# A change to a kernel

A Trainium2 kernel in raw Bass. Each change is traced through the code before it is run; then its result is given, and at the end why.

## The inputs

From the reference program:

~~~python
kernel_name = 'mk_dlrm_tower_d1_rec_r8_c48d35'
~~~

The reference program's inputs, by name, type and shape:

~~~text
dense_ctx: float32 [1024, 16]
ids: int32 [1024, 39]
tbl_0: float32 [125000, 16]
tbl_1: float32 [1250, 16]
tbl_2: float32 [1000, 16]
tbl_3: float32 [1250, 16]
tbl_4: float32 [125000, 16]
tbl_5: float32 [12500, 16]
tbl_6: float32 [1250, 16]
tbl_7: float32 [125000, 16]
tbl_8: float32 [1000, 16]
tbl_9: float32 [1250, 16]
tbl_10: float32 [12500, 16]
tbl_11: float32 [1000, 16]
tbl_12: float32 [125000, 16]
tbl_13: float32 [125000, 16]
tbl_14: float32 [1250, 16]
tbl_15: float32 [12500, 16]
tbl_16: float32 [1000, 16]
tbl_17: float32 [125000, 16]
tbl_18: float32 [1250, 16]
tbl_19: float32 [1000, 16]
tbl_20: float32 [12500, 16]
tbl_21: float32 [125000, 16]
tbl_22: float32 [1250, 16]
tbl_23: float32 [1000, 16]
tbl_24: float32 [125000, 16]
tbl_25: float32 [12500, 16]
tbl_26: float32 [1250, 16]
tbl_27: float32 [1250, 16]
tbl_28: float32 [12500, 16]
tbl_29: float32 [12500, 16]
tbl_30: float32 [12500, 16]
tbl_31: float32 [1250, 16]
tbl_32: float32 [1000, 16]
tbl_33: float32 [125000, 16]
tbl_34: float32 [125000, 16]
tbl_35: float32 [125000, 16]
tbl_36: float32 [1250, 16]
tbl_37: float32 [12500, 16]
tbl_38: float32 [125000, 16]
W_top1: float32 [400, 512]
b_top1: float32 [512]
W_top2: float32 [512, 256]
b_top2: float32 [256]
W_top3: float32 [256, 1]
L0_rec_W0: float32 [128, 1521]
L0_rec_b0: float32 [128]
L0_rec_W1: float32 [128, 4992]
L0_rec_b1: float32 [128]
L0_rec_W2: float32 [128, 4992]
L0_rec_b2: float32 [128]
~~~

## The kernel

This version passes the check below.

~~~python
from contextlib import ExitStack
import concourse.bass as bass
from concourse import mybir
F32 = mybir.dt.float32
F32R = mybir.dt.float32r
I32 = mybir.dt.int32
ALU = mybir.AluOpType
ACT = mybir.ActivationFunctionType
AX = mybir.AxisListType
P = 128
B, F, D, H = 1024, 39, 16, 128
N_CIN = 3
DENSE = 16
TOP1, TOP2 = 512, 256
BLOCK_ROWS = 128
BLOCKS = B // BLOCK_ROWS
BLOCK_COLS = BLOCK_ROWS * D
CHUNKS = 4
CHUNK = BLOCK_COLS // CHUNKS
TILES = BLOCK_COLS // P
TPC = TILES // CHUNKS
TILE_ROWS = P // D
COPIES = 3
PAIRS = COPIES * F
UNITS = -(-(F // 2 + 1) // COPIES)
JB = 4
BANKS = -(-F // JB)
T_RING = 5
Z_RING = 4
A_RING = 4
JOIN_AT = (6, 7)
J1 = F + 1
JPAD = 40
ACT_BANKS = (0, 2, 4, 6, 8)
PAIRED = 2
PAIR_AT = 5
FIELDS_OF = [min(JB, F - JB * q) for q in range(BANKS)]
DVE_BANKS = tuple(q for q in range(BANKS) if q not in ACT_BANKS)
DVE_UNITS = sum(FIELDS_OF[q] for q in DVE_BANKS)
GP_ADDS = {2: 6, 3: 8, 4: 10}
GP_STEPS = len(GP_ADDS) + 1
DVE_LOW = tuple(range(1, UNITS, 2))
DIAG_RING = 2 * TPC
ETR = 4
Y_AT = [40, 44, 48, 55] + [BANKS * (s + 2) + 5 for s in range(4, TILES)]
L2_FROM, L2_SLOTS, L2_EACH = 17, 20, 2
SLOTS = TILES * BANKS
CHUNK_SLOTS = TPC * BANKS
STEP = 4
Z_AT, Z_HI_AT, Z_LO_AT, SUM_AT = -4, -1, 0, 9
X0_TURN_AT, X0_T_AT, X1_HI_AT, X1_LO_AT = 3, 5, 34, 35
TURN_AT = [2 * CHUNK_SLOTS + x for x in (20, 23, 26, 29)]
GATHER_FROM, GATHER_STEP = 3 * CHUNK_SLOTS + 1, 3
GATHERS_FIRST = -(-(SLOTS - GATHER_FROM) // GATHER_STEP)
def dve_units_before(q):
    return sum(FIELDS_OF[x] for x in DVE_BANKS if x < q)
def low_part_count(chunk, t):
    return (UNITS // 2 if t in DVE_LOW else UNITS - UNITS // 2) * chunk + t // 2 + 1
def act_banks_before(q):
    return sum(1 for x in ACT_BANKS if x < q)
def cin_tower(nc, ids, dense_t, w0_fwd, w0_rev, w1, w2, b0, b1_rows, b2, ident, mask,
              w_top1, w_top1_dense, b_top1, w_top2, b_top2, w_top3, out, tables):
    with ExitStack() as ctx:
        def sb(name, shape, dt=F32):
            return ctx.enter_context(nc.sbuf_tensor(name, shape, dt))
        def bank(name):
            return ctx.enter_context(nc.psum_tensor(name, [P, 512], F32))
        def sem(name):
            return ctx.enter_context(nc.semaphore(name))
        w1_hi = sb("w1_hi", [P, F * H], F32R)
        w1_lo = sb("w1_lo", [P, F * H], F32R)
        w2_sb = sb("w2_sb", [P, F, H])
        w0_hi = sb("w0_hi", [PAIRS, UNITS, H], F32R)
        w0_lo = sb("w0_lo", [PAIRS, UNITS, H], F32R)
        ident_sb = sb("ident_sb", [P, P])
        b0_sb = sb("b0_sb", [P, 1])
        b1_sb = sb("b1_sb", [P, H])
        b2_sb = sb("b2_sb", [P, 1])
        b0_d = sb("b0_d", [P, 1])
        b2_d = sb("b2_d", [P, 1])
        wt1_dense = sb("wt1_dense", [DENSE, TOP1])
        wt3 = sb("wt3", [P, TOP2 // P])
        bt1 = sb("bt1", [P, TOP1 // P])
        bt2 = sb("bt2", [P, TOP2 // P])
        ids_cur = sb("ids_cur", [P, F], I32)
        emb = sb("emb", [P, F * D])
        x0 = sb("x0", [2 * F, BLOCK_COLS])
        x0_copies = sb("x0_copies", [PAIRS, 2, CHUNK])
        x0_shifted = sb("x0_shifted", [PAIRS, A_RING, CHUNK])
        x0_t = sb("x0_t", [P, TILES, JPAD])
        z = sb("z", [PAIRS, Z_RING, CHUNK])
        z_hi = sb("z_hi", [PAIRS, Z_RING, CHUNK], F32R)
        z_lo = sb("z_lo", [PAIRS, Z_RING, CHUNK], F32R)
        x1_hi = sb("x1_hi", [P, BLOCK_COLS], F32R)
        x1_lo = sb("x1_lo", [P, BLOCK_COLS], F32R)
        prod = sb("prod", [P, 2, len(ACT_BANKS), JB * H])
        gp_sum = sb("gp_sum", [P, 2, 2, H])
        dve_sum = sb("dve_sum", [P, 2, 2, H])
        x2 = sb("x2", [P, 4, H])
        x0_diag = sb("x0_diag", [P, DIAG_RING, TILE_ROWS, JPAD])
        y_sb = sb("y_sb", [P, JPAD, BLOCK_ROWS])
        feat = sb("feat", [P, N_CIN, B])
        dense = x0_shifted[0:DENSE, 0:B // CHUNK, :].rearrange("p a n -> p (a n)")
        even = prod[:, 0].rearrange("p a n -> p (a n)")
        wt1 = even[:, 0:N_CIN * TOP1].rearrange("p (n m) -> p n m", n=N_CIN)
        wt2 = even[:, N_CIN * TOP1:N_CIN * TOP1 + TOP1 // P * TOP2].rearrange("p (n m) -> p n m", n=TOP1 // P)
        w2_flat = w2_sb[:, :, :].rearrange("p j h -> p (j h)")
        h1 = w2_flat[:, 0:4 * 512].rearrange("p (m n) -> p m n", m=TOP1 // P)
        h2 = w2_flat[:, 4 * 512:6 * 512].rearrange("p (m n) -> p m n", m=TOP2 // P)
        y_out = w2_flat[0:1, 6 * 512:6 * 512 + B]
        w1_raw = y_sb[:, 0:F, :].rearrange("p j h -> p (j h)")
        raw = prod[:, :, :, :].rearrange("p a b c -> p (a b c)")
        n_w0 = UNITS * H
        w0_fwd_raw = raw[0:PAIRS, 0:n_w0]
        w0_rev_raw = raw[0:PAIRS, n_w0:2 * n_w0]
        ps_t = [bank(f"ps_t{i}") for i in range(T_RING)]
        ps_turn = bank("ps_turn")
        ps_x1 = bank("ps_x1")
        ps_y = bank("ps_y")
        consts_in = sem("consts_in")
        mask_in = sem("mask_in")
        w0_in = sem("w0_in")
        w1_in = sem("w1_in")
        w2_in = sem("w2_in")
        top_in = sem("top_in")
        ids_in = sem("ids_in")
        emb_in = sem("emb_in")
        out_done = sem("out_done")
        w0_folded = sem("w0_folded")
        w0_split = sem("w0_split")
        w1_hi_set = sem("w1_hi_set")
        w1_split = sem("w1_split")
        bias_scaled = sem("bias_scaled")
        emb_turned = sem("emb_turned")
        x0_set = sem("x0_set")
        x0_twice = sem("x0_twice")
        copies_in = [sem(f"copies_in{i}") for i in range(2)]
        shifted_in = [sem(f"shifted_in{i}") for i in range(A_RING)]
        x0_turned = sem("x0_turned")
        x0_t_set = sem("x0_t_set")
        z_set = sem("z_set")
        z_hi_set = sem("z_hi_set")
        z_lo_gp = sem("z_lo_gp")
        z_lo_dve = sem("z_lo_dve")
        z_used = sem("z_used")
        x1_hi_set = sem("x1_hi_set")
        x1_done = sem("x1_done")
        bank_done = sem("bank_done")
        dve_steps = sem("dve_steps")
        act_scaled = sem("act_scaled")
        pairs_added = sem("pairs_added")
        gp_steps = sem("gp_steps")
        joined = sem("joined")
        diag_in = [sem(f"diag_in{i}") for i in range(2)]
        y_done = sem("y_done")
        y_set = sem("y_set")
        l2_done = sem("l2_done")
        l1_feat_set = sem("l1_feat_set")
        l2_feat_set = sem("l2_feat_set")
        feat0_done = sem("feat0_done")
        top_mm = sem("top_mm")
        top_act = sem("top_act")
        block = ctx.enter_context(nc.Block())
        def z_lo_set(t):
            return z_lo_dve if t in DVE_LOW else z_lo_gp
        def ring_before(chunk, t):
            return (chunk, t - Z_RING) if t >= Z_RING else (chunk - 1, t - Z_RING + UNITS)
        def position(s, q):
            return s * BANKS + q
        def layer0_at(p):
            c, u = p // CHUNK_SLOTS + 1, p % CHUNK_SLOTS
            return [(c // CHUNKS, c % CHUNKS, u), ((c + 1) // CHUNKS, (c + 1) % CHUNKS, u - CHUNK_SLOTS)]
        def layer0_first():
            return [x for u in range(-CHUNK_SLOTS, CHUNK_SLOTS) for x in ((0, u), (1, u - CHUNK_SLOTS))]
        @block.sync
        def _(sp):
            sp.dma_start(ids_cur[:, :], ids[0]).then_inc(ids_in, 16)
            sp.dma_start(ident_sb[:, :], ident).then_inc(consts_in, 16)
            for i in range(DIAG_RING):
                sp.dma_start(x0_diag[:, i], mask).then_inc(mask_in, 16)
            sp.dma_start(b0_sb[:, :], b0).then_inc(consts_in, 16)
            sp.dma_start(b1_sb[:, :], b1_rows).then_inc(consts_in, 16)
            sp.dma_start(b2_sb[:, :], b2).then_inc(consts_in, 16)
            sp.dma_start(w0_fwd_raw, w0_fwd).then_inc(w0_in, 16)
            sp.dma_start(w0_rev_raw, w0_rev).then_inc(w0_in, 16)
            sp.dma_start(w1_raw, w1).then_inc(w1_in, 16)
            sp.dma_start(w2_sb[:, :, :], w2).then_inc(w2_in, 16)
            for t, d in ((wt1_dense[:, :], w_top1_dense), (bt1[:, :], b_top1), (bt2[:, :], b_top2),
                         (wt3[:, :], w_top3)):
                sp.dma_start(t, d).then_inc(top_in, 16)
            def next_ids(k):
                sp.wait_ge(emb_in, 16 * F * k)
                src = ids[k] if isinstance(k, int) else ids[bass.ds(k, 1)].rearrange("a p f -> (a p) f")
                sp.dma_start(ids_cur[:, :], src).then_inc(ids_in, 16)
            def diagonal(k, c):
                chunk = CHUNKS * k + c
                sp.wait_ge(x0_t_set, chunk + 1)
                sp.nop(nofuse=True)
                if not (isinstance(chunk, int) and chunk < 2):
                    sp.wait_ge(y_done, TPC * (chunk - 1))
                for r in range(TILE_ROWS):
                    rows = slice(D * r, D * r + D)
                    sp.dma_start(x0_diag[rows, TPC * (c % 2):TPC * (c % 2 + 1), r, 0:F],
                                 x0_t[rows, TPC * c:TPC * (c + 1), 0:F]).then_inc(diag_in[c % 2], 16)
            def shift(k, c, t):
                n = UNITS * (CHUNKS * k + c) + t
                place = (UNITS * c + t) % A_RING
                if not (isinstance(n, int) and n < A_RING):
                    sp.wait_ge(z_set, n - A_RING + 1)
                for g in range(COPIES):
                    by = min(COPIES * t + g, F // 2)
                    sp.dma_start(x0_shifted[F * g:F * (g + 1), place, :],
                                 x0[by:by + F, CHUNK * c:CHUNK * (c + 1)]).then_inc(shifted_in[place], 16)
            def chunk_inputs(k, c):
                chunk = CHUNKS * k + c
                if c == 0:
                    sp.wait_ge(x0_set, ETR * (k + 1))
                    sp.dma_start(x0[F:2 * F, :], x0[0:F, :]).then_inc(x0_twice, 16)
                if not (isinstance(chunk, int) and chunk < 2):
                    sp.wait_ge(x0_turned, chunk - 1)
                    sp.nop(nofuse=True)
                    sp.wait_ge(z_set, UNITS * (chunk - 1))
                for g in range(COPIES):
                    sp.dma_start(x0_copies[F * g:F * (g + 1), c % 2, :],
                                 x0[0:F, CHUNK * c:CHUNK * (c + 1)]).then_inc(copies_in[c % 2], 16)
                if c == 0:
                    sp.wait_ge(x0_twice, 16 * (k + 1))
                    sp.nop(nofuse=True)
                for t in range(UNITS):
                    shift(k, c, t)
                diagonal(k, c)
            next_ids(1)
            sp.wait_ge(mask_in, 16 * DIAG_RING)
            for c in range(CHUNKS):
                chunk_inputs(0, c)
            next_ids(2)
            chunk_inputs(1, 0)
            with sp.Fori(1, BLOCKS - 2) as k:
                for c in range(1, CHUNKS):
                    chunk_inputs(k, c)
                next_ids(k + 2)
                chunk_inputs(k + 1, 0)
            for c in range(1, CHUNKS):
                chunk_inputs(BLOCKS - 2, c)
            for c in range(CHUNKS):
                chunk_inputs(BLOCKS - 1, c)
            sp.wait_ge(z_set, UNITS * CHUNKS * BLOCKS)
            sp.dma_start(dense, dense_t).then_inc(top_in, 16)
            sp.wait_ge(gp_steps, GP_STEPS * (TILES * BLOCKS - 1))
            sp.dma_start(wt1, w_top1).then_inc(top_in, 16)
            sp.dma_start(wt2, w_top2).then_inc(top_in, 16)
            sp.wait_ge(top_act, 2 * 7)
            sp.dma_start(out.rearrange("b a -> a b"), y_out[:, :]).then_inc(out_done, 16)
            sp.wait_ge(out_done, 16)
        @block.gpsimd
        def _(gp):
            def gather(f):
                gp.indirect_dma_start(emb[:, D * f:D * f + D], None, tables[f],
                                      bass.IndirectOffsetOnAxis(ap=ids_cur[:, f:f + 1], axis=0)).then_inc(emb_in, 16)
            def layer0(k, c, u):
                t, r = divmod(u - Z_LO_AT, STEP)
                if r == 0 and 0 <= t < UNITS and t not in DVE_LOW:
                    n = (k * CHUNKS + c) * UNITS + t
                    b = (c * UNITS + t) % Z_RING
                    gp.wait_ge(z_hi_set, n + 1)
                    if not (isinstance(n, int) and n < Z_RING):
                        gp.wait_ge(z_used, n - Z_RING + 1)
                    gp.tensor_tensor(z_lo[:, b, :], z[:, b, :], z_hi[:, b, :].bitcast(F32),
                                     ALU.subtract).then_inc(z_lo_gp, 1)
            def add(k, s, n, early):
                g = TILES * k + s
                pair = prod[:, s % 2]
                x = list(GP_ADDS).index(n)
                if x > 0:
                    gp.wait_ge(gp_steps, GP_STEPS * g + x)
                if n == PAIRED:
                    gp.wait_ge(pairs_added, g + 1)
                else:
                    gp.wait_ge(act_scaled, len(ACT_BANKS) * g + n + 1)
                gp.tensor_tensor(pair[:, 0, :], pair[:, 0, :], pair[:, n, :], ALU.add).then_inc(gp_steps, 1)
                if x == len(GP_ADDS) - 1:
                    gp.wait_ge(gp_steps, GP_STEPS * g + x + 1)
                    if not (early and s < 2):
                        gp.wait_ge(joined, 2 * (g - 1))
                    gp.tensor_tensor(gp_sum[:, s % 2].rearrange("p a h -> p (a h)"), pair[:, 0, 0:2 * H],
                                     pair[:, 0, 2 * H:4 * H], ALU.add).then_inc(gp_steps, 1)
            def block_of(k, first, prepares, gathers):
                for p in range(SLOTS):
                    s, q = divmod(p, BANKS)
                    for n, at in GP_ADDS.items():
                        if q == at % BANKS and not (first and p < at):
                            add(k, s - at // BANKS, n, first)
                    for ahead, c, u in layer0_at(p):
                        if ahead == 0 or prepares:
                            layer0(k + ahead, c, u)
                    f, r = divmod(p - GATHER_FROM, GATHER_STEP)
                    if gathers and r == 0 and f >= 0:
                        if f == 0:
                            gp.wait_ge(emb_turned, ETR * (k + 2))
                            gp.wait_ge(ids_in, 16 * (k + 3))
                            gp.nop(nofuse=True)
                        gather(f)
                    f, r = divmod(p, GATHER_STEP)
                    if prepares and r == 0 and f + GATHERS_FIRST < F:
                        if f == 0:
                            gp.nop(nofuse=True)
                        gather(f + GATHERS_FIRST)
            gp.wait_ge(ids_in, 16)
            for f in range(F):
                gather(f)
            for c, u in layer0_first():
                layer0(0, c, u)
            gp.wait_ge(emb_turned, ETR)
            gp.wait_ge(ids_in, 16 * 2)
            for f in range(GATHERS_FIRST):
                gather(f)
            block_of(0, True, True, True)
            with gp.Fori(1, BLOCKS - 2) as k:
                block_of(k, False, True, True)
            block_of(BLOCKS - 2, False, True, False)
            block_of(BLOCKS - 1, False, False, False)
            for n, at in GP_ADDS.items():
                if at >= BANKS:
                    add(BLOCKS - 1, TILES - 1, n, False)
        @block.scalar
        def _(act):
            def turned(k, r):
                if r == 0 and not (isinstance(k, int) and k == 0):
                    act.wait_ge(copies_in[1], 16 * COPIES * (CHUNKS // 2) * k)
                    for place in range(A_RING):
                        act.wait_ge(shifted_in[place], 16 * COPIES * (UNITS * CHUNKS // A_RING) * k)
                act.wait_ge(emb_turned, ETR * k + r + 1)
                act.activation(
                    x0[0:F, :].rearrange("p (b d) -> p d b", d=D)[:, 4 * r:4 * r + 4, :],
                    ps_turn[0:F, :].rearrange("p (d b) -> p d b", d=4), ACT.Copy).then_inc(x0_set, 1)
            def layer0(k, c, u):
                chunk = CHUNKS * k + c
                cols = slice(c * CHUNK, (c + 1) * CHUNK)
                known = isinstance(chunk, int)
                if u == X0_T_AT:
                    act.wait_ge(x0_turned, chunk + 1)
                    if not (known and chunk < CHUNKS):
                        act.wait_ge(dve_steps, DVE_UNITS * TPC * (chunk - CHUNKS + 1))
                        act.wait_ge(diag_in[c % 2], 16 * TILE_ROWS * (2 * k + c // 2 - 1))
                    act.activation(
                        x0_t[:, TPC * c:TPC * (c + 1), 0:F],
                        ps_turn[:, :].rearrange("p (t j) -> p t j", t=TPC)[:, :, 0:F],
                        ACT.Copy).then_inc(x0_t_set, 1)
                t, r = divmod(u - Z_HI_AT, STEP)
                if r == 0 and 0 <= t < UNITS:
                    n = UNITS * chunk + t
                    b = (c * UNITS + t) % Z_RING
                    act.wait_ge(z_set, n + 1)
                    if not (known and n < Z_RING):
                        act.wait_ge(z_used, n - Z_RING + 1)
                        was, tw = ring_before(chunk, t)
                        act.wait_ge(z_lo_set(tw), low_part_count(was, tw))
                    act.activation(z_hi[:, b, :], z[:, b, :], ACT.Copy).then_inc(z_hi_set, 1)
                if u == X1_HI_AT:
                    act.wait_ge(z_used, UNITS * (chunk + 1))
                    if not (known and chunk < CHUNKS):
                        act.wait_ge(bank_done, BANKS * TPC * (chunk - CHUNKS + 1))
                    act.activation(x1_hi[:, cols], ps_x1[:, :], ACT.Identity,
                                   bias=b0_sb[:, 0:1]).then_inc(x1_hi_set, 1)
            def store_y(k, s):
                act.wait_ge(y_done, TILES * k + s + 1)
                act.activation(y_sb[:, :, TILE_ROWS * s:TILE_ROWS * (s + 1)],
                               ps_y[:, 0:TILE_ROWS * JPAD].rearrange("p (b j) -> p j b", j=JPAD),
                               ACT.Copy).then_inc(y_set, 1)
            def cin_features(k):
                act.wait_ge(l2_done, k + 1)
                act.activation(feat[:, 1, bass.ds(BLOCK_ROWS * k, BLOCK_ROWS)], y_sb[:, F, :],
                               ACT.Copy).then_inc(l1_feat_set, 1)
                act.activation(feat[:, 2, bass.ds(BLOCK_ROWS * k, BLOCK_ROWS)], ps_y[:, 0:BLOCK_ROWS],
                               ACT.Identity, bias=b2_d[:, 0:1]).then_inc(l2_feat_set, 1)
            def block_of(k, first, prepares):
                for p in range(SLOTS):
                    s, q = divmod(p, BANKS)
                    g = TILES * k + s
                    if q in ACT_BANKS:
                        n = ACT_BANKS.index(q)
                        if n == 0 and (s >= 2 or not first):
                            act.wait_ge(gp_steps, GP_STEPS * (g - 1))
                        act.wait_ge(bank_done, BANKS * g + q + 1)
                        for x in range(JB):
                            j = JB * q + x
                            ins = act.activation(prod[:, s % 2, n, H * x:H * (x + 1)],
                                                 ps_t[(BANKS * s + q) % T_RING][:, H * x:H * (x + 1)],
                                                 ACT.Copy, scale=x0_t[:, s, j:j + 1])
                        ins.then_inc(act_scaled, 1)
                    if p - 1 + SLOTS in Y_AT and not first:
                        store_y(k - 1, Y_AT.index(p - 1 + SLOTS))
                    if p == L2_FROM + L2_SLOTS and not first:
                        cin_features(k - 1)
                    if p - 1 in Y_AT:
                        if p - 1 == Y_AT[0] and not first:
                            act.wait_ge(l1_feat_set, k)
                        store_y(k, Y_AT.index(p - 1))
                    for ahead, c, u in layer0_at(p):
                        if ahead == 0 or prepares:
                            layer0(k + ahead, c, u)
                    if prepares and p - 2 in TURN_AT:
                        turned(k + 1, TURN_AT.index(p - 2))
            act.wait_ge(w0_in, 16 * 2)
            act.wait_ge(w0_folded, 1)
            act.activation(w0_hi[:, :, :].rearrange("p t h -> p (t h)"), w0_fwd_raw, ACT.Copy).then_inc(w0_split, 1)
            act.wait_ge(consts_in, 16 * 4)
            act.activation(b0_d[:, :], b0_sb[:, :], ACT.Copy, scale=float(D)).then_inc(bias_scaled, 1)
            act.activation(b2_d[:, :], b2_sb[:, :], ACT.Copy, scale=float(D)).then_inc(bias_scaled, 1)
            act.wait_ge(w1_in, 16)
            act.activation(w1_hi[:, :], w1_raw, ACT.Copy).then_inc(w1_hi_set, 1)
            act.wait_ge(bias_scaled, 2)
            for r in range(ETR):
                turned(0, r)
            for c, u in layer0_first():
                layer0(0, c, u)
            act.wait_ge(w1_split, 1)
            act.wait_ge(w0_split, 2)
            block_of(0, True, True)
            with act.Fori(1, BLOCKS - 1) as k:
                block_of(k, False, True)
            block_of(BLOCKS - 1, False, False)
            for s in range(TILES):
                if Y_AT[s] >= SLOTS:
                    store_y(BLOCKS - 1, s)
            cin_features(BLOCKS - 1)
            for half in range(2):
                for m in range(TOP1 // P):
                    act.wait_ge(top_mm, 7 * half + m + 1)
                    if m == 0 and half == 1:
                        act.wait_ge(top_mm, 6)
                    act.activation(h1[:, m, :], ps_t[m][:, :], ACT.Relu, bias=bt1[:, m:m + 1]).then_inc(top_act, 1)
                for m in range(TOP2 // P):
                    act.wait_ge(top_mm, 7 * half + 5 + m)
                    act.activation(h2[:, m, :], (ps_turn, ps_x1)[m][:, :], ACT.Relu,
                                   bias=bt2[:, m:m + 1]).then_inc(top_act, 1)
                act.wait_ge(top_mm, 7 * half + 7)
                act.activation(y_out[:, 512 * half:512 * half + 512], ps_y[0:1, :], ACT.Copy).then_inc(top_act, 1)
        @block.vector
        def _(dve):
            def layer0(k, c, u):
                chunk = CHUNKS * k + c
                cols = slice(c * CHUNK, (c + 1) * CHUNK)
                known = isinstance(chunk, int)
                t, r = divmod(u - Z_AT, STEP)
                if r == 0 and 0 <= t < UNITS:
                    n = UNITS * chunk + t
                    b = (c * UNITS + t) % Z_RING
                    if t == 0:
                        dve.wait_ge(copies_in[c % 2], 16 * COPIES * (2 * k + c // 2 + 1))
                    if not (known and n < Z_RING):
                        was, tw = ring_before(chunk, t)
                        dve.wait_ge(z_lo_set(tw), low_part_count(was, tw))
                    place = (UNITS * c + t) % A_RING
                    fills = UNITS * CHUNKS // A_RING * k + (UNITS * c + t) // A_RING + 1
                    dve.wait_ge(shifted_in[place], 16 * COPIES * fills)
                    dve.tensor_tensor(z[:, b, :], x0_shifted[:, place, :], x0_copies[:, c % 2, :],
                                      ALU.mult).then_inc(z_set, 1)
                t, r = divmod(u - Z_LO_AT, STEP)
                if r == 0 and t in DVE_LOW:
                    n = UNITS * chunk + t
                    b = (c * UNITS + t) % Z_RING
                    dve.wait_ge(z_hi_set, n + 1)
                    if not (known and n < Z_RING):
                        dve.wait_ge(z_used, n - Z_RING + 1)
                    dve.tensor_tensor(z_lo[:, b, :], z[:, b, :], z_hi[:, b, :].bitcast(F32),
                                      ALU.subtract).then_inc(z_lo_dve, 1)
                if u == X1_LO_AT:
                    dve.wait_ge(x1_hi_set, chunk + 1)
                    dve.scalar_tensor_tensor(x1_lo[:, cols], ps_x1[:, :], b0_sb[:, 0:1], x1_hi[:, cols].bitcast(F32),
                                             ALU.add, ALU.subtract).then_inc(x1_done, 1)
                    dve.tensor_reduce(feat[:, 0, bass.ds(BLOCK_ROWS * k + CHUNK // D * c, CHUNK // D)],
                                      ps_x1[:, :].rearrange("p (b d) -> p b d", d=D), AX.X,
                                      ALU.add).then_inc(x1_done, 1)
            def join(k, s, step, early):
                g = TILES * k + s
                mine = dve_sum[:, s % 2].rearrange("p a h -> p (a h)")
                if step == 0:
                    dve.wait_ge(gp_steps, GP_STEPS * (g + 1))
                    dve.wait_ge(dve_steps, DVE_UNITS * (g + 1))
                    dve.tensor_tensor(mine, mine, gp_sum[:, s % 2].rearrange("p a h -> p (a h)"),
                                      ALU.add).then_inc(joined, 1)
                else:
                    dve.wait_ge(joined, 2 * g + 1)
                    if not early:
                        dve.wait_ge(y_done, g - 3)
                    dve.tensor_tensor(x2[:, s % 4, :], dve_sum[:, s % 2, 0, :], dve_sum[:, s % 2, 1, :],
                                      ALU.add).then_inc(joined, 1)
            def block_of(k, first, prepares):
                for p in range(SLOTS):
                    s, q = divmod(p, BANKS)
                    g = TILES * k + s
                    if q in DVE_BANKS:
                        if q == DVE_BANKS[0] and s % TPC == 0:
                            dve.wait_ge(x0_t_set, CHUNKS * k + s // TPC + 1)
                        for x in range(FIELDS_OF[q]):
                            n = dve_units_before(q) + x
                            j = JB * q + x
                            mine = dve_sum[:, s % 2, n % 2, :]
                            t_j = ps_t[(BANKS * s + q) % T_RING][:, H * x:H * (x + 1)]
                            if n >= 2:
                                dve.wait_ge(dve_steps, DVE_UNITS * g + n - 1)
                            elif n == 0 and (s >= 2 or not first):
                                dve.wait_ge(joined, 2 * (g - 1))
                            if x == 0:
                                dve.wait_ge(bank_done, BANKS * g + q + 1)
                            if n == 1:
                                dve.tensor_scalar(mine, t_j, x0_t[:, s, j:j + 1], None, ALU.mult).then_inc(dve_steps, 1)
                            else:
                                dve.scalar_tensor_tensor(mine, t_j, x0_t[:, s, j:j + 1], b1_sb[:, :] if n == 0 else mine,
                                                         ALU.mult, ALU.add).then_inc(dve_steps, 1)
                    if q == PAIR_AT:
                        dve.wait_ge(act_scaled, len(ACT_BANKS) * g + PAIRED + 1)
                        dve.tensor_tensor(prod[:, s % 2, PAIRED, :], prod[:, s % 2, PAIRED, :], prod[:, s % 2, PAIRED - 1, :],
                                          ALU.add).then_inc(pairs_added, 1)
                    if q in JOIN_AT and s > 0:
                        join(k, s - 1, JOIN_AT.index(q), first and s - 1 < 4)
                    if q in JOIN_AT and s == 0 and not first:
                        join(k - 1, TILES - 1, JOIN_AT.index(q), False)
                    for ahead, c, u in layer0_at(p):
                        if ahead == 0 or prepares:
                            layer0(k + ahead, c, u)
            dve.wait_ge(w0_in, 16 * 2)
            dve.tensor_tensor(w0_fwd_raw, w0_fwd_raw, w0_rev_raw, ALU.add).then_inc(w0_folded, 1)
            dve.wait_ge(w0_split, 1)
            dve.tensor_tensor(w0_lo[:, :, :].rearrange("p t h -> p (t h)"), w0_fwd_raw,
                              w0_hi[:, :, :].rearrange("p t h -> p (t h)").bitcast(F32),
                              ALU.subtract).then_inc(w0_split, 1)
            dve.wait_ge(w1_hi_set, 1)
            dve.tensor_tensor(w1_lo[:, :], w1_raw, w1_hi[:, :].bitcast(F32), ALU.subtract).then_inc(w1_split, 1)
            dve.wait_ge(consts_in, 16 * 4)
            for c, u in layer0_first():
                layer0(0, c, u)
            block_of(0, True, True)
            with dve.Fori(1, BLOCKS - 1) as k:
                block_of(k, False, True)
            block_of(BLOCKS - 1, False, False)
            join(BLOCKS - 1, TILES - 1, 0, False)
            join(BLOCKS - 1, TILES - 1, 1, False)
            dve.wait_ge(x1_done, 2 * CHUNKS * BLOCKS)
            dve.wait_ge(bias_scaled, 2)
            dve.tensor_scalar(feat[:, 0, :], feat[:, 0, :], b0_d[:, 0:1], None, ALU.add).then_inc(feat0_done, 1)
        @block.tensor
        def _(pe):
            def turn(k, r):
                if r == 0:
                    if not (isinstance(k, int) and k == 0):
                        pe.wait_ge(x0_t_set, CHUNKS * k)
                    pe.wait_ge(emb_in, 16 * F * (k + 1))
                else:
                    pe.wait_ge(x0_set, ETR * k + r)
                pe.nop(nofuse=True)
                for x in range(4):
                    ins = pe.transpose(ps_turn[0:F, BLOCK_ROWS * x:BLOCK_ROWS * (x + 1)],
                                       emb[:, :].rearrange("p (j d) -> p d j", d=D)[:, 4 * r + x, :],
                                       ident_sb[:, :])
                ins.then_inc(emb_turned, 1)
            def layer0(k, c, u):
                chunk = CHUNKS * k + c
                known = isinstance(chunk, int)
                if u == X0_TURN_AT:
                    if c == 0:
                        pe.wait_ge(x0_set, ETR * (k + 1))
                    else:
                        pe.wait_ge(x0_t_set, chunk)
                    pe.wait_ge(copies_in[c % 2], 16 * COPIES * (2 * k + c // 2 + 1))
                    for t in range(TPC):
                        ins = pe.transpose(ps_turn[:, P * t:P * t + PAIRS], x0_copies[:, c % 2, P * t:P * (t + 1)],
                                           ident_sb[0:PAIRS, 0:PAIRS])
                    ins.then_inc(x0_turned, 1)
                t, r = divmod(u - SUM_AT, STEP)
                if r == 0 and 0 <= t < UNITS:
                    n = UNITS * chunk + t
                    b = (c * UNITS + t) % Z_RING
                    if t == 0 and not (known and chunk == 0):
                        pe.wait_ge(x1_done, 2 * chunk)
                    pe.wait_ge(z_lo_set(t), low_part_count(chunk, t))
                    pe.matmul(ps_x1[:, :], w0_hi[:, t, :], z_hi[:, b, :], start=(t == 0), stop=False)
                    pe.matmul(ps_x1[:, :], w0_lo[:, t, :], z_hi[:, b, :], start=False, stop=False)
                    pe.matmul(ps_x1[:, :], w0_hi[:, t, :], z_lo[:, b, :], start=False,
                              stop=(t == UNITS - 1)).then_inc(z_used, 1)
            def sum_over_d(k, s):
                g = TILES * k + s
                c = s // TPC
                if s % TPC == 0:
                    pe.wait_ge(diag_in[c % 2], 16 * TILE_ROWS * (2 * k + c // 2 + 1))
                if s > 0:
                    pe.wait_ge(y_set, g)
                elif not (isinstance(k, int) and k == 0):
                    pe.wait_ge(l2_feat_set, k)
                pe.wait_ge(joined, 2 * (g + 1))
                pe.matmul(ps_y[:, 0:TILE_ROWS * JPAD], x2[:, s % 4, :],
                          x0_diag[:, s % DIAG_RING].rearrange("p b j -> p (b j)"), start=True, stop=True).then_inc(y_done, 1)
            def layer2(k, j):
                if j == 0:
                    pe.wait_ge(y_set, TILES * (k + 1))
                ins = pe.matmul(ps_y[:, 0:BLOCK_ROWS], w2_sb[:, j, :], y_sb[:, j, :], start=(j == 0), stop=(j == F - 1))
                if j == F - 1:
                    ins.then_inc(l2_done, 1)
            def block_of(k, first, prepares):
                for p in range(SLOTS):
                    s, q = divmod(p, BANKS)
                    g = TILES * k + s
                    if q == 0 and s % TPC == 0:
                        pe.wait_ge(x1_done, 2 * (CHUNKS * k + s // TPC) + 1)
                    if not (first and p < T_RING):
                        so, qo = divmod(p - T_RING, BANKS)
                        go = TILES * k + so
                        if qo in ACT_BANKS:
                            pe.wait_ge(act_scaled, len(ACT_BANKS) * go + act_banks_before(qo) + 1)
                        else:
                            pe.wait_ge(dve_steps, DVE_UNITS * go + dve_units_before(qo + 1))
                    w = FIELDS_OF[q] * H
                    ps = ps_t[p % T_RING][:, 0:w]
                    cols = slice(P * s, P * (s + 1))
                    js = slice(JB * H * q, JB * H * q + w)
                    pe.matmul(ps, x1_hi[:, cols], w1_hi[:, js], start=True, stop=False)
                    pe.matmul(ps, x1_hi[:, cols], w1_lo[:, js], start=False, stop=False)
                    pe.matmul(ps, x1_lo[:, cols], w1_hi[:, js], start=False, stop=True).then_inc(bank_done, 1)
                    if p + SLOTS in Y_AT and not first:
                        sum_over_d(k - 1, Y_AT.index(p + SLOTS))
                    if p in Y_AT:
                        sum_over_d(k, Y_AT.index(p))
                    if not first and L2_FROM <= p < L2_FROM + L2_SLOTS:
                        for j in range(L2_EACH * (p - L2_FROM), min(F, L2_EACH * (p - L2_FROM + 1))):
                            layer2(k - 1, j)
                    for ahead, c, u in layer0_at(p):
                        if ahead == 0 or prepares:
                            layer0(k + ahead, c, u)
                    if prepares and p in TURN_AT:
                        turn(k + 1, TURN_AT.index(p))
            pe.wait_ge(consts_in, 16 * 4)
            for r in range(ETR):
                turn(0, r)
            pe.wait_ge(w0_split, 2)
            for c, u in layer0_first():
                layer0(0, c, u)
            pe.wait_ge(w1_split, 1)
            block_of(0, True, True)
            pe.wait_ge(w2_in, 16)
            with pe.Fori(1, BLOCKS - 1) as k:
                block_of(k, False, True)
            block_of(BLOCKS - 1, False, False)
            for s in range(TILES):
                if Y_AT[s] >= SLOTS:
                    sum_over_d(BLOCKS - 1, s)
            for j in range(F):
                layer2(BLOCKS - 1, j)
            pe.wait_ge(top_in, 16 * 7)
            pe.wait_ge(feat0_done, 1)
            pe.wait_ge(l2_feat_set, BLOCKS)
            for half in range(2):
                rows = slice(512 * half, 512 * half + 512)
                for m in range(TOP1 // P):
                    if half == 0:
                        pe.wait_ge(dve_steps, DVE_UNITS * TILES * BLOCKS)
                        pe.wait_ge(act_scaled, len(ACT_BANKS) * TILES * BLOCKS)
                    else:
                        pe.wait_ge(top_act, m + 1)
                    for n in range(N_CIN):
                        pe.matmul(ps_t[m][:, :], wt1[:, n, P * m:P * (m + 1)], feat[:, n, rows], start=(n == 0), stop=False)
                    pe.matmul(ps_t[m][:, :], wt1_dense[:, P * m:P * (m + 1)], dense[:, rows], start=False,
                              stop=True).then_inc(top_mm, 1)
                for m in range(TOP2 // P):
                    pe.wait_ge(top_act, 7 * half + TOP1 // P)
                    for n in range(TOP1 // P):
                        ins = pe.matmul((ps_turn, ps_x1)[m][:, :], wt2[:, n, P * m:P * (m + 1)], h1[:, n, :],
                                        start=(n == 0), stop=(n == TOP1 // P - 1))
                    ins.then_inc(top_mm, 1)
                pe.wait_ge(top_act, 7 * half + 6)
                for n in range(TOP2 // P):
                    ins = pe.matmul(ps_y[0:1, :], wt3[:, n:n + 1], h2[:, n, :], start=(n == 0), stop=(n == TOP2 // P - 1))
                ins.then_inc(top_mm, 1)
def _pair_layout(w, reverse):
    import numpy as np
    o = np.zeros((COPIES, F, UNITS, H), w.dtype)
    j = np.arange(F)
    for t in range(UNITS):
        for g in range(COPIES):
            s = COPIES * t + g
            if s > F // 2 or (reverse and s == 0):
                continue
            k = (j + s) % F
            o[g, :, t, :] = (w[:, k, j] if reverse else w[:, j, k]).T
    return o.reshape(PAIRS, UNITS * H)
def kernel(**inputs):
    import numpy as np
    import concourse.bacc as _bacc
    from concourse import mybir as _mybir
    from concourse.bass_utils import run_bass_kernel_spmd as _run
    a = {n: np.asarray(v) for n, v in inputs.items()}
    mask = np.zeros((P, TILE_ROWS, JPAD), np.float32)
    for p in range(P):
        mask[p, p // D, F] = 1.0
    arrays = {
        "ids": a["ids"].reshape(BLOCKS, BLOCK_ROWS, F),
        "dense_t": a["dense_ctx"].T,
        "w0_fwd": _pair_layout(a["L0_rec_W0"].reshape(H, F, F), False),
        "w0_rev": _pair_layout(a["L0_rec_W0"].reshape(H, F, F), True),
        "w1": a["L0_rec_W1"].reshape(H, F, H).transpose(2, 1, 0).reshape(H, F * H),
        "w2": a["L0_rec_W2"].reshape(H, F, H).transpose(2, 1, 0),
        "b0": a["L0_rec_b0"].reshape(H, 1),
        "b1_rows": np.broadcast_to(a["L0_rec_b1"], (P, H)),
        "b2": a["L0_rec_b2"].reshape(H, 1),
        "ident": np.eye(P, dtype=np.float32),
        "mask": mask,
        "w_top1": a["W_top1"][:N_CIN * H].reshape(N_CIN, H, TOP1).transpose(1, 0, 2),
        "w_top1_dense": a["W_top1"][N_CIN * H:],
        "b_top1": a["b_top1"].reshape(TOP1 // P, P).T,
        "w_top2": a["W_top2"].reshape(TOP1 // P, P, TOP2).transpose(1, 0, 2),
        "b_top2": a["b_top2"].reshape(TOP2 // P, P).T,
        "w_top3": a["W_top3"].reshape(TOP2 // P, P).T,
    }
    for f in range(F):
        arrays[f"tbl_{f}"] = a[f"tbl_{f}"]
    nc = _bacc.Bacc("TRN2", target_bir_lowering=False, num_devices=1)
    args, maps = {}, {}
    for n, v in arrays.items():
        v = np.ascontiguousarray(v)
        maps[f"in_{n}"] = v
        args[n] = nc.dram_tensor(f"in_{n}", v.shape, _mybir.dt.from_np(v.dtype), kind="ExternalInput").ap()
    tables = [args.pop(f"tbl_{f}") for f in range(F)]
    out = nc.dram_tensor("out_0", (B, 1), _mybir.dt.float32, kind="ExternalOutput").ap()
    cin_tower(nc, **args, out=out, tables=tables)
    return _run(nc, [maps], core_ids=[0]).results[0]["out_0"]
~~~

## The check

Each version is built for the chip and then run in the instruction-level simulator with its race detector on. The run must end, and the outputs must be finite and agree with the reference within bounds. A version can fail by a data race, a semaphore race, a deadlock, NaN or inf, wrong values, a read of memory that it has not written, or a refusal by the build. The simulator fills memory that was never written with NaN and refuses most reads of bytes that still belong to an earlier tile.

## Change 1, to the kernel above

~~~diff
--- before.py
+++ after.py
@@ -28,21 +28,21 @@
 T_RING = 5
 Z_RING = 4
 A_RING = 4
-JOIN_AT = (6, 7)
+JOIN_AT = (1, 2, 3, 4)
+JOINS = len(JOIN_AT)
 J1 = F + 1
 JPAD = 40
 ACT_BANKS = (0, 2, 4, 6, 8)
-PAIRED = 2
-PAIR_AT = 5
 FIELDS_OF = [min(JB, F - JB * q) for q in range(BANKS)]
 DVE_BANKS = tuple(q for q in range(BANKS) if q not in ACT_BANKS)
 DVE_UNITS = sum(FIELDS_OF[q] for q in DVE_BANKS)
-GP_ADDS = {2: 6, 3: 8, 4: 10}
+DVE_ADDS = 4
+GP_ADDS = {1: 3, 2: 5, 3: 7}
 GP_STEPS = len(GP_ADDS) + 1
 DVE_LOW = tuple(range(1, UNITS, 2))
 DIAG_RING = 2 * TPC
 ETR = 4
-Y_AT = [40, 44, 48, 55] + [BANKS * (s + 2) + 5 for s in range(4, TILES)]
+Y_AT = [42, 46, 50, 54] + [BANKS * (s + 2) + 1 for s in range(4, TILES)]
 L2_FROM, L2_SLOTS, L2_EACH = 17, 20, 2
 SLOTS = TILES * BANKS
 CHUNK_SLOTS = TPC * BANKS
@@ -148,7 +148,6 @@
         bank_done = sem("bank_done")
         dve_steps = sem("dve_steps")
         act_scaled = sem("act_scaled")
-        pairs_added = sem("pairs_added")
         gp_steps = sem("gp_steps")
         joined = sem("joined")
         diag_in = [sem(f"diag_in{i}") for i in range(2)]
@@ -246,7 +245,7 @@
                 chunk_inputs(BLOCKS - 1, c)
             sp.wait_ge(z_set, UNITS * CHUNKS * BLOCKS)
             sp.dma_start(dense, dense_t).then_inc(top_in, 16)
-            sp.wait_ge(gp_steps, GP_STEPS * (TILES * BLOCKS - 1))
+            sp.wait_ge(joined, JOINS * (TILES * BLOCKS - 1))
             sp.dma_start(wt1, w_top1).then_inc(top_in, 16)
             sp.dma_start(wt2, w_top2).then_inc(top_in, 16)
             sp.wait_ge(top_act, 2 * 7)
@@ -273,15 +272,12 @@
                 x = list(GP_ADDS).index(n)
                 if x > 0:
                     gp.wait_ge(gp_steps, GP_STEPS * g + x)
-                if n == PAIRED:
-                    gp.wait_ge(pairs_added, g + 1)
-                else:
-                    gp.wait_ge(act_scaled, len(ACT_BANKS) * g + n + 1)
+                gp.wait_ge(act_scaled, len(ACT_BANKS) * g + n + 1)
                 gp.tensor_tensor(pair[:, 0, :], pair[:, 0, :], pair[:, n, :], ALU.add).then_inc(gp_steps, 1)
                 if x == len(GP_ADDS) - 1:
                     gp.wait_ge(gp_steps, GP_STEPS * g + x + 1)
                     if not (early and s < 2):
-                        gp.wait_ge(joined, 2 * (g - 1))
+                        gp.wait_ge(joined, JOINS * (g - 1))
                     gp.tensor_tensor(gp_sum[:, s % 2].rearrange("p a h -> p (a h)"), pair[:, 0, 0:2 * H],
                                      pair[:, 0, 2 * H:4 * H], ALU.add).then_inc(gp_steps, 1)
             def block_of(k, first, prepares, gathers):
@@ -381,6 +377,8 @@
                         n = ACT_BANKS.index(q)
                         if n == 0 and (s >= 2 or not first):
                             act.wait_ge(gp_steps, GP_STEPS * (g - 1))
+                        if n == DVE_ADDS and (s >= 2 or not first):
+                            act.wait_ge(joined, JOINS * (g - 2) + 2)
                         act.wait_ge(bank_done, BANKS * g + q + 1)
                         for x in range(JB):
                             j = JB * q + x
@@ -476,12 +474,18 @@
                 g = TILES * k + s
                 mine = dve_sum[:, s % 2].rearrange("p a h -> p (a h)")
                 if step == 0:
+                    dve.wait_ge(dve_steps, DVE_UNITS * (g + 1))
+                    dve.wait_ge(act_scaled, len(ACT_BANKS) * g + DVE_ADDS + 1)
+                else:
+                    dve.wait_ge(joined, JOINS * g + step)
+                if step < 2:
+                    dve.tensor_tensor(mine, mine, prod[:, s % 2, DVE_ADDS, 2 * H * step:2 * H * (step + 1)],
+                                      ALU.add).then_inc(joined, 1)
+                elif step == 2:
                     dve.wait_ge(gp_steps, GP_STEPS * (g + 1))
-                    dve.wait_ge(dve_steps, DVE_UNITS * (g + 1))
                     dve.tensor_tensor(mine, mine, gp_sum[:, s % 2].rearrange("p a h -> p (a h)"),
                                       ALU.add).then_inc(joined, 1)
                 else:
-                    dve.wait_ge(joined, 2 * g + 1)
                     if not early:
                         dve.wait_ge(y_done, g - 3)
                     dve.tensor_tensor(x2[:, s % 4, :], dve_sum[:, s % 2, 0, :], dve_sum[:, s % 2, 1, :],
@@ -501,7 +505,7 @@
                             if n >= 2:
                                 dve.wait_ge(dve_steps, DVE_UNITS * g + n - 1)
                             elif n == 0 and (s >= 2 or not first):
-                                dve.wait_ge(joined, 2 * (g - 1))
+                                dve.wait_ge(joined, JOINS * (g - 1))
                             if x == 0:
                                 dve.wait_ge(bank_done, BANKS * g + q + 1)
                             if n == 1:
@@ -509,10 +513,6 @@
                             else:
                                 dve.scalar_tensor_tensor(mine, t_j, x0_t[:, s, j:j + 1], b1_sb[:, :] if n == 0 else mine,
                                                          ALU.mult, ALU.add).then_inc(dve_steps, 1)
-                    if q == PAIR_AT:
-                        dve.wait_ge(act_scaled, len(ACT_BANKS) * g + PAIRED + 1)
-                        dve.tensor_tensor(prod[:, s % 2, PAIRED, :], prod[:, s % 2, PAIRED, :], prod[:, s % 2, PAIRED - 1, :],
-                                          ALU.add).then_inc(pairs_added, 1)
                     if q in JOIN_AT and s > 0:
                         join(k, s - 1, JOIN_AT.index(q), first and s - 1 < 4)
                     if q in JOIN_AT and s == 0 and not first:
@@ -535,8 +535,8 @@
             with dve.Fori(1, BLOCKS - 1) as k:
                 block_of(k, False, True)
             block_of(BLOCKS - 1, False, False)
-            join(BLOCKS - 1, TILES - 1, 0, False)
-            join(BLOCKS - 1, TILES - 1, 1, False)
+            for step in range(JOINS):
+                join(BLOCKS - 1, TILES - 1, step, False)
             dve.wait_ge(x1_done, 2 * CHUNKS * BLOCKS)
             dve.wait_ge(bias_scaled, 2)
             dve.tensor_scalar(feat[:, 0, :], feat[:, 0, :], b0_d[:, 0:1], None, ALU.add).then_inc(feat0_done, 1)
@@ -588,7 +588,7 @@
                     pe.wait_ge(y_set, g)
                 elif not (isinstance(k, int) and k == 0):
                     pe.wait_ge(l2_feat_set, k)
-                pe.wait_ge(joined, 2 * (g + 1))
+                pe.wait_ge(joined, JOINS * (g + 1))
                 pe.matmul(ps_y[:, 0:TILE_ROWS * JPAD], x2[:, s % 4, :],
                           x0_diag[:, s % DIAG_RING].rearrange("p b j -> p (b j)"), start=True, stop=True).then_inc(y_done, 1)
             def layer2(k, j):
~~~

### Trace

1. Hunks in order.
 - Constants: `JOIN_AT` becomes (1, 2, 3, 4) and `JOINS` = 4. `PAIRED` and `PAIR_AT` go, `DVE_ADDS` = 4 comes, and `GP_ADDS` becomes {1: 3, 2: 5, 3: 7}. `Y_AT` moves.
 - Semaphore `pairs_added` is removed.
 - SP: the gate before `wt1`/`wt2` moves from `gp_steps` to `joined`.
 - GpSimd: `add` always waits on `act_scaled`; the `gp_sum` gate scales by `JOINS`.
 - ACT: a new `joined` wait before group 4 of `prod`.
 - DVE `join`: four steps, two of them reading `prod[..., 4, ...]`. The n == 0 gate scales, the pair add goes, and the tail becomes a loop.
 - PE: `sum_over_d` waits for `JOINS * (g + 1)`.

2. Names and counts. `PAIRED`, `PAIR_AT` and `pairs_added` appear nowhere else in the kernel once the hunks are applied. F = 39 and JB = 4 give BANKS = 10, TILES = 16, TPC = 4, SLOTS = 160. `DVE_UNITS` = 4·4 + 3 = 19. `GP_STEPS` is 3 + 1 = 4 as before: three adds and one fold. `joined` rises by 4 per tile, 512 in all. No count disagrees.

3. Is each product added exactly once? ACT fills groups 0..4 from banks 0, 2, 4, 6, 8. GpSimd adds 1, 2 and 3 into 0, then folds columns 0:256 with 256:512 into `gp_sum`. Steps 0 and 1 add group 4's columns 0:256 and 256:512 into `mine`, which is 2·128 = 256 wide; step 2 adds `gp_sum`, and step 3 adds the two halves into `x2`. All 20 ACT fields and 19 DVE fields appear once, and the bias once through n == 0.

4. GpSimd waits. For n = 1 the wait is `5g + 2`, so groups 0 and 1 are both written. For n = 2, 3 the waits are 5g+3 and 5g+4. ACT increments only on the fourth activation of a group; its queue is strict FIFO as the Trainium skill's PSUM page says, so the count covers all four. The chain through `pair[:, 0]` is held by `GP_STEPS * g + x` with x = 1, 2, then 3 before the fold. The removed `pairs_added` wait guarded DVE's addition into group 2, which no longer exists.

5. Do the new `at` values reach every tile? All are below 10, so `at // BANKS` is 0 and each tile does its adds at its own q = 3, 5, 7. With `first`, p < at cannot hold when q == at. The tail loop under `if at >= BANKS` is empty, and tile 127's adds run at p = 153, 155, 157. None is lost or repeated.

6. Can ACT overwrite products still being read? Groups 0..3 of tile g are gated by `gp_steps >= 4(g - 1)`, every GpSimd step through tile g-2. Group 4 is read by DVE, which that count does not cover. The new line `act.wait_ge(joined, JOINS * (g - 2) + 2)` covers it: for g = 2 the value is 2, steps 0 and 1 of tile 0; for g = 16 it is 58, tile 14 with its two reads. Tiles 0 and 1 skip it, having no earlier products. The raw weights occupy 2·896 = 1792 floats, short of group 4 at 2048, and `w0_split` >= 2 precedes the loop anyway.

7. DVE reads and writes. Step 0 waits for `dve_steps >= 19(g + 1)` and `act_scaled >= 5g + 5`, so both the accumulator and group 4 exist. Steps 1, 2, 3 wait for 4g+1, 4g+2, 4g+3, closing each same-engine read after write; VectorE's automatic per-op DRAIN alone would not. Step 2 also waits for `gp_steps >= 4(g + 1)`. Tile g's first unit, at q = 1, precedes the join of g-1 at that slot but uses the other parity; it waits for `joined >= 4(g - 1)`, all four steps of g-2. `gp_sum` has the same gate. The new operands are fp32 in SBUF, all starting at partition 0, so legal and in one quadrant.

8. `x2` and `Y_AT`. The list is 42, 46, 50, 54, then 61, 71, ..., 151 (s = 13), 161, 171. Join step 3 of tile s sits at 10(s+1)+4: 14, 24, 34, 44, 54, ..., 164. Each sum comes after its join, and PE waits for `4(g + 1)`. Overwriting an `x2` slot waits for `y_done >= g - 3`: tile 4 at 54 needs sum 0 at 42; tile 8 at 94 needs sum 4 at 61; tile 15 at 164 needs sum 11 at 131; the next block's tiles 2 and 3 at 194 and 204 need sums 14 and 15 at 161 and 171. The four `early` tiles have no earlier slot owner.

9. `ps_y` and `y_sb`. Stores of sums 14 and 15 fall at ACT slots 2 and 12 of the next block; layer 2 begins at 17 with `y_set >= 16(k+1)` for its own block. It ends at 36, features follow at 37, and sum 0 at 42 waits for `l2_feat_set`. Store 0 at 43 follows `l1_feat_set`. Between later sums, `y_set >= g` keeps PE off a bank being read. Tiles 14 and 15 alone meet the tail test `>= SLOTS`, on both PE and ACT.

10. Could the shifted schedule deadlock? Running the wait positions for tile g: join 0 at 10g+1 (for g-1) needs ACT at 10g-2; step 2 at 10g+3 needs GpSimd at 10g-3. GpSimd's fold at 10g+7 needs tile g-2's join, at 10(g-1)+4. ACT's group-4 wait at 10g+8 needs the join step at 10(g-1)+2. Each points to an earlier slot. For SP, `diagonal` of chunk 2 needs sums through 3, now at 54; chunk 3 needs 91, the next block's chunks 131 and 171, all earlier than before. `next_ids` follows chunk 3's diagonal, and the gather consuming it is at 121. No cycle forms.

11. The end of the kernel. `wt1` and `wt2` cover 1536 + 1024 = 2560 floats, the whole even half including group 4. Is `joined >= 4·127` enough? The last even tile is g = 126; its step 2 had waited for all its GpSimd steps and steps 0 and 1 had read group 4. Tile 127 uses the odd half. The DVE tail runs steps 0..3 for tile 127, and PE's last sum waits for 512, exactly the total.

12. Weighing: no open suspicion remains. The riskiest new access is DVE's read of `prod[:, s % 2, DVE_ADDS, ...]` against ACT's rewrite two tiles later, closed by `act.wait_ge(joined, JOINS * (g - 2) + 2)`; the weight DMA over the same bytes is closed by the `joined` gate on SP. The forecast is a pass.

Verdict before the run: it passes the check (chance of passing: 94 in 100).

### Result

The version passed the check.

## Why change 1 passed

A near version failed with a data race:

~~~text
RaceCondition: Single-core race (core 0)
WRITE(prod) without proper synchronization with prior op READ(prod) which is DVE instruction #3309, but this WRITE is only synchronized with DVE instructions through #3285. The current op is SDMA packets on HWDGE queue of SP (qSPDynamicHW) engines 0,1,2,3,4,5,6,7,8,9,10,11,12,13,14,15 (#1062 on engine 0).
Prior Instruction I-9240 : DVE TensorTensor wait:S[act_scaled]>=635 out=[dt.float32@dve_sum_set:[[512, 128], [1, 256]]] in=[dt.float32@dve_sum_set:[[512, 128], [1, 256]], dt.float32@prod_set+2048:[[5120, 128], [1, 256]]] op=AluOpType.add  update:S[joined]++1
[cut]
~~~

From that version to this one:

~~~diff
--- before.py
+++ after.py
@@ -246,5 +246,5 @@
             sp.wait_ge(z_set, UNITS * CHUNKS * BLOCKS)
             sp.dma_start(dense, dense_t).then_inc(top_in, 16)
-            sp.wait_ge(gp_steps, GP_STEPS * (TILES * BLOCKS - 1))
+            sp.wait_ge(joined, JOINS * (TILES * BLOCKS - 1))
             sp.dma_start(wt1, w_top1).then_inc(top_in, 16)
             sp.dma_start(wt2, w_top2).then_inc(top_in, 16)
~~~

The place most easily broken is the end, where `wt1` and `wt2` are loaded over the even half of `prod`: 3·512 + 4·256 = 2560 floats, so `wt2` (1536 to 2560) covers group 4 at 2048. The change makes DVE a late reader of that group, in `prod[:, s % 2, DVE_ADDS, ...]`.

The near version keeps `sp.wait_ge(gp_steps, ...)`, 4·127 = 508. That shows GpSimd done through tile 126, but GpSimd never reads group 4. In the message, I-9240 waits for `act_scaled>=635` = 5·126 + 5, reads `prod_set+2048` and adds 1 to `joined`: step 0 of tile 126. The write is on `qSPDynamicHW`, likely the `wt2` load; the message does not name it.

This version waits for `joined >= 508`, reached only after all four steps of tile 126. Steps 0 and 1 have then read group 4, and step 2 has waited for `gp_steps`. Tile 127 uses the odd half.

In the kernel before the change the `gp_steps` gate sufficed: DVE's only `prod` access in the loop, the pair add, came before GpSimd's add through `pairs_added`. The deciding rule, that a buffer's refill must be ordered after its last readers, rests on the code and the message.

On a chip. No chip run of this version is shown, and a pass in the simulator leaves that open.

The trace in hindsight. The forecast was right. Step 11 decided it: "is `joined >= 4·127` enough?" is answered with tile 126's group 4 reads, the first of which (step 0) is the read that the near version's message names. Step 6 closes the other rewrite of group 4, by ACT, with `JOINS * (g - 2) + 2`. Step 12 put ACT's rewrite first and the SP gate second; both are closed by quoted lines. The run ending settles step 10's question of a cycle. What happens without the new ACT wait is not run.

To carry over. When a change gives a buffer a reader on another engine, recheck each later overwrite of it, the one-off refill at the kernel's end included: its wait must cover the new reader, directly or through a chain of waits, not only the old one.
